# A change to a kernel

A Trainium2 kernel in raw Bass. Each change is traced through the code before it is run; then its result is given, and at the end why.

## The inputs

From the reference program:

~~~python
kernel_name = 'mk_adaln_attn_ffn_d1_seqx_r8_8cbaf1'
~~~

The reference program's inputs, by name, type and shape:

~~~text
x: float32 [128, 32, 256]
itok_B_0_7: int32 [128]
itok_B_1_198: int32 [128]
L0_cond_weights: float32 [8, 32, 32]
L0_attn_wq: float32 [256, 256]
L0_attn_wk: float32 [256, 256]
L0_attn_wv: float32 [256, 256]
L0_attn_wp: float32 [256, 256]
L0_cond2_weights: float32 [200, 32, 32]
L0_ffn_router_w: float32 [256, 16]
L0_ffn_gate_w: float32 [16, 256, 96]
L0_ffn_up_w: float32 [16, 256, 96]
L0_ffn_down_w: float32 [16, 96, 256]
~~~

## The kernel

This version passes the check below. Parts that the changes do not touch are left out, as marked.

~~~python
import concourse.bass as bass
from concourse import mybir
from contextlib import ExitStack
P = 128
BATCH, SEQ, D = 128, 32, 256
TOKENS = BATCH * SEQ
TILES = TOKENS // P
TG = 4
GROUPS = TILES // TG
GT = TG * P
BT = P // SEQ
KC = D // P
# ... lines 13 to 16 left out
E, F, TOPK = 16, 96, 2
ROW = D + 2
PITCH = TOKENS + P
EXPERT_TILES = (TOKENS * TOPK + E * (P - 1)) // P + 1
LAG = 3
DEEP = 8
# ... lines 23 to 28 stand in the diff
Y_ROWS = TOKENS * TOPK
fp32 = mybir.dt.float32
bf16 = mybir.dt.bfloat16
i32 = mybir.dt.int32
# ... lines 33 to 35 left out
AX = mybir.AxisListType
# ... lines 37 to 39 left out
def build_in(ctx, nc, x, sub, cond, w_mix1, wq, wk, wv, wp, w_mix2, w_router, w_gate, w_up, w_down, out):
    def sb(name, shape, dt=fp32):
        return ctx.enter_context(nc.sbuf_tensor(name, shape, dt))
    def sem(name):
        return ctx.enter_context(nc.semaphore(name))
# ... lines 45 to 48 left out
    X = sb("X", [P, TILES, D])
# ... lines 50 to 57 left out
    bd2 = [sb(f"bd2_{i}", [P, TG, BT, SEQ]) for i in range(2)]
# ... lines 59 to 63 left out
    am = sb("am", [P, 4])
# ... lines 65 to 67 left out
    rw = sb("rw", [P, KC, E])
    ident = sb("ident", [P, P])
    ident_b = sb("ident_b", [P, P], bf16)
    ones = sb("ones", [P, P])
# ... lines 72 to 77 stand in the diff
    half = sb("half", [P, 2, TG])
    expert_no = sb("expert_no", [P, E])
    cen = sb("cen", [P, 2, TG, D])
    o_sb = cen[:, 1]
    stats = sb("stats", [P, 2, TG, 6])
    mv = sb("mv", [P, 2, TG, 2])
# ... lines 84 to 90 stand in the diff
    s1 = step_of[:, 0, :]
# ... lines 92 to 98 stand in the diff
    s_row = sb("s_row", [P, GT])
    qT = [sb(f"qT{i}", [P, KC, GT]) for i in range(2)]
    kT = sb("kT", [P, KC, GT])
    v_sb = sb("v_sb", [P, TG, H, VW])
    sc = [sb(f"sc{i}", [P, H, SEQ]) for i in range(2)]
    mx = [sb(f"mx{i}", [P, H]) for i in range(2)]
    pr = [sb(f"pr{i}", [P, SLOTS, SLOTS, SEQ]) for i in range(2)]
    pT = [sb(f"pT{i}", [P, SLOTS, P]) for i in range(2)]
# ... lines 107 to 124 stand in the diff
    posf = sb("posf", [P, TG, TOPK])
    posi = sb("posi", [P, TG, TOPK], i32)
    GU_WORDS, DW_WORDS, PAD_WORDS = KC * E * 2 * F, E * D, PADS * ROW
# ... lines 128 to 140 left out
    eighth = sb("eighth", [P, E])
# ... lines 142 to 154 left out
    expert_of = sb("expert_of", [P, EXPERT_TILES + DEEP], i32)
    bank = [ctx.enter_context(nc.psum_tensor(f"bank{i}", [P, 512], fp32)) for i in range(8)]
    ps_a, ps_q, ps_k, ps_pt, ps_o, ps_c = bank[0], bank[1], bank[2], bank[5], bank[6], bank[7]
    ps_s = [bank[3], bank[4]]
    ps_h = [ps_c, ps_a]
    ids_in, w_in, rw_in = sem("ids_in"), sem("w_in"), sem("rw_in")
    mix_got, mix_put, mix_in = [[sem(f"{n}{i}") for i in range(m)] for n, m in (("mix_got", 2), ("mix_put", 3), ("mix_in", 3))]
    x_in = [sem("x_in0"), sem("x_in1")]
# ... lines 163 to 177 stand in the diff
    y_put = [sem(f"y_put{i}") for i in range(DEEP)]
    xeT_ready, xeT_copied, gu_ready, silu_ok, hh_ok, hhT_ready, hhT_copied, ye_ready, ye_copied = [
        sem(n) for n in ("xeT_ready", "xeT_copied", "gu_ready", "silu_ok", "hh_ok", "hhT_ready", "hhT_copied", "ye_ready", "ye_copied")]
    fin_in = [sem(f"fin_in{i}") for i in range(FIN)]
    passed = sem("passed")
    pair_ok, fin_ok, out_put = sem("pair_ok"), sem("fin_ok"), sem("out_put")
    def wait(eng, s, g, per_group, nth, lag=0):
# ... lines 185 to 198 stand in the diff
    def both_of(a, c):
        if a is None and c is None:
            return None
        return slice(0 if a is not None else 1, 2 if c is not None else 1)
    def stand(eng):
        eng.sem_inc(passed, 1)
    def since(eng, s, k, ago, first=1):
        if isinstance(k, int) and k < ago:
            return
        eng.wait_ge(s, k - ago + first)
    def tiles(eng, step, begin=None):
# ... lines 210 to 238 left out
    with nc.Block() as block:
        @block.sync
        def _(sp):
# ... lines 242 to 286 left out
            def iteration(it, a, b, c, d, par):
                spread_k(a, par)
                spread_v(a)
                if isinstance(it, int) and it == 0:
                    zero_kx1()
# ... lines 292 to 309 left out
            def first_rows(i):
# ... lines 311 to 314 left out
                if isinstance(i, int) and i == 0:
                    sp.wait_ge(scattered, 16 * TOPK * TILES)
                    sp.wait_ge(padded, 16)
                return [sp.snap(r, donate=True, min_val=0, max_val=E * PITCH - P) for r in rows]
            def load_rows(k, j, i, row):
# ... lines 320 to 322 left out
                sp.dma_start(xe[j], routed[bass.ds(row[j], P), :]).then_inc(xe_in[j], 16)
# ... lines 324 to 326 left out
            def load_pair(q, j, i):
                wait(sp, fin_ok, q, 1, 1, lag=FIN)
                sp.dma_start(fin[j], y_v[:, bass.ds(q * TF, TF), :, :]).then_inc(fin_in[j], 16)
# ... lines 330 to 332 left out
        def _(pool):
            g_ = nc.gpsimd
            g_.iota(pad_no[:, :], [[1, PADS]], base=Y_ROWS, channel_multiplier=0, allow_small_or_imprecise_dtypes=True)
            g_.iota(pad_at[:, 0:1], [[0, 1]], base=0, channel_multiplier=PADS, allow_small_or_imprecise_dtypes=True)
# ... lines 337 to 347 stand in the diff
            g_.affine_select(out=seen[:, :, :], in_=seen[:, :, :], compare_op=ALU.is_ge, fill=0.0, base=0, pattern=[[-SEQ, BT], [-1, SEQ]], channel_multiplier=1)
            g_.affine_select(out=own[:, :], in_=own[:, :], compare_op=ALU.is_ge, fill=0.0, base=0, pattern=[[-SEQ, BT]], channel_multiplier=1)
            g_.affine_select(out=eighth[:, :], in_=eighth[:, :], compare_op=ALU.is_ge, fill=0.0, base=0, pattern=[[-(P // E), E]], channel_multiplier=1)
# ... lines 351 to 354 left out
            g_.tensor_copy(ident_b[:, :], ident[:, :]).then_inc(const_ok, 1)
            pool.wait_ge(ids_in, 32)
            for i, table in enumerate((w_mix1, w_mix2)):
                g_.indirect_dma_start(mix_rows[i], None, table.rearrange("s c d -> s (c d)"),
                                      bass.IndirectOffsetOnAxis(ap=ids[:, i:i + 1], axis=0)).then_inc(mix_got[i], 16)
            g_.memset(mix[0][:, :, :], 0.0).then_inc(mixz_ok, 1)
# ... lines 361 to 363 left out
            def spread(dst, i, g):
                src = mix[i][:, bass.ds(g * TG, TG), :].unsqueeze(2).to_broadcast([P, TG, BT, SEQ])
                return g_.tensor_tensor(dst[:, :, :, :], src, own[:, :].unsqueeze(1).unsqueeze(3).to_broadcast([P, TG, BT, SEQ]), ALU.mult)
            def spread1(g, par):
                if g is not None:
                    wait(pool, y_ready, g, 2, 2, lag=2)
# ... lines 370 to 414 left out
            def iteration(it, a, b, c, d, par):
                spread2(c, par)
                scatter(d, 0)
                rstd_(it, both_of(a, c))
                sub_max(b, 0)
                zero_pad(it)
                scatter(d, 1)
                diag_(a)
                next_spread1(a, par)
                put_pad(it)
                scatter(d, 2)
                sub_max(b, 1)
                scatter(d, 3)
                sub_max(b, 2)
                sub_max(b, 3)
            def without_a(it, a, b, c, d, par):
# ... lines 431 to 440 left out
            def without_b(it, a, b, c, d, par):
# ... lines 442 to 459 left out
            def add_pair(q, j, i):
                pool.wait_ge(fin_in[j], 16 * i + 16)
                g_.tensor_tensor(fin[j][:, :, 0, :], fin[j][:, :, 0, :], fin[j][:, :, 1, :], ALU.add).then_inc(pair_ok, 1)
            parts(pool, add_pair)
        @block.scalar
        def _(act):
            a_ = nc.scalar
            a_.memzero(kx[0][:, :, :, :]).then_inc(zero0_ok, 1)
            act.wait_ge(wT_ps, 1)
            for i in range(2):
                a_.activation(wT[:, 2 * i:2 * i + 2, :, :], ps_s[i][:, :].bitcast(bf16).rearrange("p (w c o) -> p w c o", w=2, c=KC), ACT.Copy).then_inc(wT_ok, 1)
            def centre(it, a):
# ... lines 472 to 493 stand in the diff
                wait(act, srow_ready, g, 1, 1)
                wait(act, k_scaled, g, 2, 2, lag=1)
                a_.activation(s_row[:, :], ps_a[:, :], ACT.Copy).then_inc(srow_copied, 1)
            def copy_q(g, par, cc):
                if g is None:
                    return
                wait(act, q_ready, g, 2, cc + 1)
                wait(act, sc_ready, g, TG, TG, lag=2)
                a_.activation(qT[par][:, cc, :], ps_q[:, :], ACT.Copy).then_inc(q_copied, 1)
            def copy_v(g, n):
                if g is None:
                    return
                wait(act, v_ready, g, 2, n + 1)
                wait(act, s1_ok, g, 1, 1)
                wait(act, v_put, g, 16, 16, lag=1)
                src = (ps_q, ps_k)[n]
# ... lines 510 to 513 left out
            def exp_(g, t):
                if g is None:
                    return
                wait(act, sub_ok, g, TG, t + 1)
                if t >= 2:
                    wait(act, pT_ready, g, TG, t - 1)
                else:
                    wait(act, pT_ready, g, TG, TG + t - 1, lag=1)
                a_.activation(pr[t % 2][:, :, :, :].rearrange("p c s j -> p s c j"),
                              sc[t % 2][:, :, :].rearrange("p (s c) j -> p s c j", c=SLOTS), ACT.Exp).then_inc(exp_ok, 1)
            def copy_pT(g, t):
                if g is None:
                    return
                wait(act, pT_ready, g, TG, t + 1)
                if t >= 2:
                    wait(act, o_ready, g, TG, t - 1)
                else:
                    wait(act, o_ready, g, TG, TG + t - 1, lag=1)
                a_.activation(pT[t % 2][:, :, :], ps_pt[:, :].rearrange("p (c i) -> p c i", c=SLOTS), ACT.Copy).then_inc(pT_copied, 1)
            def copy_h(g, n):
                if g is None:
                    return
# ... lines 536 to 614 stand in the diff
                    since(act, gu_ready, k, 2)
                    a_.activation(xeT[j % 2], bank[j % 2][:, 0:D].rearrange("p (c t) -> p c t", c=KC), ACT.Copy).then_inc(xeT_copied, 1)
                if not (isinstance(k, int) and not 1 <= k <= EXPERT_TILES):
# ... lines 618 to 620 left out
                    a_.activation(sg[n], bank[2 + n][:, 0:F], ACT.Silu).then_inc(silu_ok, 1)
                if not (isinstance(k, int) and k < 3):
# ... lines 623 to 625 left out
                    a_.activation(ye[n], bank[6 + n % 2][:, 0:D], ACT.Copy).then_inc(ye_copied, 1)
            tiles(act, step)
            def put_out(q, j, i):
                wait(act, fin_ok, q, 1, 1)
                act.dma_start(out_v[:, bass.ds(q * TF, TF), :], X[:, bass.ds(q * TF, TF), :]).then_inc(out_put, 16)
            parts(act, put_out)
        @block.vector
        def _(dve):
            v = nc.vector
            dve.wait_ge(w_in, 64)
            v.tensor_reduce(wabs[:, :], w_nat[:, :, :, :], AX.XY, ALU.add, apply_absolute_value=True).then_inc(wabs_ok, 1)
# ... lines 637 to 649 left out
            dve.wait_ge(const_ok, 1)
# ... lines 651 to 655 left out
            def stats1(g, n):
                if g is None:
                    return
                wait(dve, y_ready, g, 2, n + 1)
                for t in (2 * n, 2 * n + 1):
                    v.bn_stats(stats[:, 0, t, :], (ps_q, ps_k)[n][:, (t % 2) * D:(t % 2 + 1) * D])
            def moments(it, a, c):
                which = both_of(a, c)
# ... lines 664 to 666 left out
                for n in range(which.start, which.stop):
                    for t in range(TG):
                        v.bn_aggr(mv[:, n, t, :], stats[:, n, t, :])
# ... lines 670 to 709 stand in the diff
                wait(dve, k_ready, g, 2, cc + 1)
                wait(dve, srow_copied, g, 1, 1)
                wait(dve, kx_in, g, 16 * HC, 16 * HC, lag=1)
                v.tensor_tensor(kT[:, cc, :], ps_k[:, :], s_row[:, :], ALU.mult).then_inc(k_scaled, 1)
            def scale_scores(g, par, t):
# ... lines 715 to 719 left out
                else:
                    wait(dve, exp_ok, g, TG, TG + t - 1, lag=1)
                v.scalar_tensor_tensor(out=sc[t % 2][:, :, :], in0=ps_s[t % 2][:, :].rearrange("p (h j) -> p h j", j=SEQ), scalar=s_qk[par][:, t:t + 1],
                                       in1=causal[:, :].unsqueeze(1).to_broadcast([P, H, SEQ]), op0=ALU.mult, op1=ALU.add).then_inc(sc_scaled, 1)
                dve.drain()
                v.tensor_reduce(mx[t % 2][:, :], sc[t % 2][:, :, :], AX.X, ALU.max).then_inc(mx_ok, 1)
            def norm_o(g, t):
                if g is None:
# ... lines 728 to 734 stand in the diff
                v.reciprocal(rs[:, :], o[:, :, HD])
                dve.drain()
                v.tensor_tensor(o_sb[:, t, :].rearrange("p (h r) -> p h r", r=HD), o[:, :, 0:HD], rs[:, :].unsqueeze(2).to_broadcast([P, H, HD]),
                                ALU.mult).then_inc(o_ok, 1)
                dve.drain()
                v.bn_stats(stats[:, 1, t, :], o_sb[:, t, :])
            def residual(g, n):
                if g is None:
                    return
                wait(dve, proj_ready, g, 2, n + 1)
                for k in range(2):
                    t = 2 * n + k
                    xt = X[:, bass.ds(g * TG + t, 1), :].rearrange("p o d -> p (o d)")
                    last = v.scalar_tensor_tensor(out=xt, in0=ps_h[n][:, k * D:(k + 1) * D], scalar=s_p[:, t:t + 1], in1=xt, op0=ALU.mult, op1=ALU.add)
                last.then_inc(x1_ok, 1)
            def route(g):
# ... lines 751 to 782 stand in the diff
                wait(dve, rank_ready, g, 1, 1)
                v.tensor_tensor(pos[:, :, :], ps_a[:, 0:TG * E].rearrange("p (t e) -> p t e", e=E),
                                filled[:, :].unsqueeze(1).to_broadcast([P, TG, E]), ALU.add)
                dve.drain()
                v.tensor_tensor(filled[:, :], filled[:, :], ps_a[:, TG * E:(TG + 1) * E], ALU.add).then_inc(rank_used, 1)
# ... lines 788 to 791 left out
                v.tensor_copy(posi[:, :, :], posf[:, :, :]).then_inc(pos_ok, 1)
            def iteration(it, a, b, c, d, par):
                place(d)
                stats1(a, 0)
                stats1(a, 1)
                moments(it, a, c)
                scale_scores(b, 1 - par, 0)
                quantise(it, a, c, par)
                scale_scores(b, 1 - par, 1)
                scale_scores(b, 1 - par, 2)
                residual(c, 0)
                residual(c, 1)
                norm_o(b, 0)
                scale_scores(b, 1 - par, 3)
                scale_k(a, 0)
                norm_o(b, 1)
                scale_k(a, 1)
                norm_o(b, 2)
                route(c)
                choose(c)
                norm_o(b, 3)
            def without_a(it, a, b, c, d, par):
# ... lines 814 to 828 left out
            def without_b(it, a, b, c, d, par):
# ... lines 830 to 903 left out
        def _(pe):
            t_ = nc.tensor
            pe.wait_ge(wabs_ok, 1)
            pe.wait_ge(const_ok, 1)
            t_.matmul(bank[0][:, 0:4], ones[:, :], wabs[:, :], start=True, stop=True).then_inc(am_sum, 1)
            def transpose_w():
                pe.wait_ge(am_ok, 1)
                for i in range(4):
                    ps = ps_s[i // 2][:, :].bitcast(bf16).rearrange("p (w c o) -> p w c o", w=2, c=KC)
# ... lines 913 to 916 left out
            def mix1(g, par, n):
# ... lines 918 to 925 left out
                wait(pe, v_copied, g, 2, n + 1, lag=1)
                for k in range(2):
                    t = 2 * n + k
# ... lines 929 to 954 stand in the diff
                    last = t_.matmul(ps[:, :], wT[:, w, c, cc * P:(cc + 1) * P], xq[:, c, :], start=(c == 0), stop=(c == KC - 1))
                last.then_inc(done, 1)
            def project_qk(g, cc):
                if g is None:
# ... lines 959 to 968 stand in the diff
                    wait(pe, k_scaled, g, 2, 1)
                project_T(g, 1, cc, ps_k, k_ready)
            def project_v(g, n):
# ... lines 972 to 981 left out
                last.then_inc(v_ready, 1)
            def scores(g, par, t):
# ... lines 984 to 990 left out
                else:
                    wait(pe, sc_scaled, g, TG, TG + t - 1, lag=1)
# ... lines 993 to 998 left out
            def transpose_p(g, t):
# ... lines 1000 to 1004 left out
                else:
                    wait(pe, pT_copied, g, TG, TG, lag=1)
# ... lines 1007 to 1009 left out
            def attend(g, par, t):
# ... lines 1011 to 1013 left out
                if t == 0:
                    wait(pe, vx_in, g, 16 * SLOTS, 16 * SLOTS)
                    wait(pe, o_ok, g, TG, TG, lag=1)
# ... lines 1017 to 1021 left out
                        last = t_.matmul(o[b * SEQ:(b + 1) * SEQ, :, c, :], pT[t % 2][:, c, b * SEQ:(b + 1) * SEQ],
                                         vx[:, t * BT + b, :, c * VW:(c + 1) * VW], start=True, stop=True)
                last.then_inc(o_ready, 1)
            def project_o(g, n):
# ... lines 1026 to 1032 stand in the diff
                    wait(pe, srow_copied, g, 1, 3)
                for k in range(2):
                    t = 2 * n + k
                    for c in range(KC):
                        last = t_.matmul(ps_h[n][:, k * D:(k + 1) * D], oq[:, c, t * P:(t + 1) * P], wT[:, 3, c, :], start=(c == 0), stop=(c == KC - 1))
                last.then_inc(proj_ready, 1)
            def mix2(g, par, n):
# ... lines 1040 to 1059 stand in the diff
                    return
# ... lines 1061 to 1085 stand in the diff
                t_.matmul(ps_a[:, 0:TG * E], before[:, :], m, start=False, stop=True, skip_group_check=True)
                for k in range(TG):
                    last = t_.matmul(ps_a[:, TG * E:(TG + 1) * E], ones_b[:, :], m[:, k * E:(k + 1) * E], start=(k == 0), stop=(k == TG - 1), skip_group_check=True)
                last.then_inc(rank_ready, 1)
            def iteration(it, a, b, c, d, par):
                mix1(a, par, 0)
                mix1(a, par, 1)
                if isinstance(it, int) and it == 0:
                    transpose_w()
                rank(d)
                scores(b, 1 - par, 0)
                scores(b, 1 - par, 1)
# ... lines 1098 to 1122 stand in the diff
            def without_a(it, a, b, c, d, par):
                rank(d)
                scores(b, 1 - par, 0)
# ... lines 1126 to 1160 stand in the diff
            def experts_of(i):
                experts = registers(pe, "expert", DEEP + 2, i)
                if isinstance(i, int) and i >= EXPERT_TILES // DEEP:
# ... lines 1164 to 1207 left out
~~~

## The check

Each version is built for the chip and then run in the instruction-level simulator with its race detector on. The run must end, and the outputs must be finite and agree with the reference within bounds. A version can fail by a data race, a semaphore race, a deadlock, NaN or inf, wrong values, a read of memory that it has not written, or a refusal by the build. The simulator fills memory that was never written with NaN and refuses most reads of bytes that still belong to an earlier tile.

## Change 1, to the kernel above

~~~diff
--- before.py
+++ after.py
@@ -23,6 +23,7 @@
 TF, FIN = 2, 4
 PADS = 16
 EPS = 1e-5
+AMAX_MIN = 1e-5 * EPS ** 0.5
 MAGIC = 1.5 * 2.0 ** 23
 QMAX = 127.0
 NEG = -1e30
@@ -72,6 +73,7 @@
     ones_b = sb("ones_b", [P, P], bf16)
     before = sb("before", [P, P], bf16)
     zeros = sb("zeros", [P, GT])
+    warm = sb("warm", [P, 1])
     causal = sb("causal", [P, SEQ])
     seen = sb("seen", [P, BT, SEQ])
     own = sb("own", [P, BT])
@@ -84,7 +86,6 @@
     veps = sb("veps", [P, 2, TG])
     rstd = sb("rstd", [P, 2, TG])
     amax = sb("amax", [P, 2, TG])
-    inv = sb("inv", [P, 2, TG])
     mul = sb("mul", [P, 2, TG])
     nmean = sb("nmean", [P, 2, TG])
     step_of = sb("step_of", [P, 2, TG])
@@ -92,7 +93,6 @@
     s_qk = [sb(f"s_qk{i}", [P, TG]) for i in range(2)]
     s_v = sb("s_v", [P, TG])
     s_p = sb("s_p", [P, TG])
-    qn = sb("qn", [P, 2, TG, D], bf16)
     diag = sb("diag", [P, TG, P])
     xq = sb("xq", [P, KC, GT], bf16)
     oq = sb("oq", [P, KC, GT], bf16)
@@ -107,18 +107,13 @@
     rs = sb("rs", [P, H])
     hrow = sb("hrow", [P, TG, TOPK, ROW])
     hT = sb("hT", [P, KC, GT])
-    scT = sb("scT", [E, GT])
-    rmax = sb("rmax", [P, TG])
-    rsub = sb("rsub", [P, TG, E])
-    rexp = sb("rexp", [P, TG, E])
     top = sb("top", [P, TG, 8])
     topi = sb("topi", [P, TG, 8], u32)
-    topf = sb("topf", [P, TG, TOPK])
+    second = sb("second", [P, TG])
+    ratio = sb("ratio", [P, TG])
     hot = sb("hot", [P, TG, TOPK, E])
     both = sb("both", [P, TG, E], bf16)
     den = sb("den", [P, TG])
-    deni = sb("deni", [P, TG])
-    dest = sb("dest", [P, TG, TOPK])
     filled = sb("filled", [P, E])
     pos = sb("pos", [P, TG, E])
     posh = sb("posh", [P, TG, TOPK, E])
@@ -163,15 +158,15 @@
     const_ok, mixz_ok, zero0_ok, zero1_ok = sem("const_ok"), sem("mixz_ok"), sem("zero0_ok"), sem("zero1_ok")
     wabs_ok, am_sum, am_ok, wT_ps, wT_ok = [sem(n) for n in ("wabs_ok", "am_sum", "am_ok", "wT_ps", "wT_ok")]
     bd1_ok, bd2_ok = sem("bd1_ok"), sem("bd2_ok")
-    y_ready, var_ok, rstd_ok, centred, s1_ok, z1_ok, z2_ok, q1_ok, q2_ok = [sem(n) for n in ("y_ready", "var_ok", "rstd_ok", "centred", "s1_ok", "z1_ok", "z2_ok", "q1_ok", "q2_ok")]
+    y_ready, var_ok, rstd_ok, centred, o_centred, mul_ok, s1_ok, z1_ok, z2_ok = [sem(n) for n in ("y_ready", "var_ok", "rstd_ok", "centred", "o_centred", "mul_ok", "s1_ok", "z1_ok", "z2_ok")]
     diag_ok, xqT_ready, xqT_copied, srow_ready, srow_copied = [sem(n) for n in ("diag_ok", "xqT_ready", "xqT_copied", "srow_ready", "srow_copied")]
     q_ready, q_copied, k_ready, k_scaled, v_ready, v_copied = [sem(n) for n in ("q_ready", "q_copied", "k_ready", "k_scaled", "v_ready", "v_copied")]
     kx_in, v_put, vx_in = sem("kx_in"), sem("v_put"), sem("vx_in")
     sc_ready, sc_scaled, mx_ok, sub_ok, exp_ok = [sem(n) for n in ("sc_ready", "sc_scaled", "mx_ok", "sub_ok", "exp_ok")]
     pT_ready, pT_copied, o_ready, o_ok = [sem(n) for n in ("pT_ready", "pT_copied", "o_ready", "o_ok")]
     oqT_ready, oqT_copied, proj_ready, x1_ok, h_ready, h_copied = [sem(n) for n in ("oqT_ready", "oqT_copied", "proj_ready", "x1_ok", "h_ready", "h_copied")]
-    hT_ready, hT_copied, scT_ready, scT_copied, rt_ready, rsub_ok, rexp_ok, both_ok, rank_ready, rank_used, pos_ok, scattered = [
-        sem(n) for n in ("hT_ready", "hT_copied", "scT_ready", "scT_copied", "rt_ready", "rsub_ok", "rexp_ok", "both_ok", "rank_ready", "rank_used", "pos_ok", "scattered")]
+    hT_ready, hT_copied, rt_ready, second_ok, rt_read, ratio_ok, both_ok, rank_ready, rank_used, pos_ok, scattered = [
+        sem(n) for n in ("hT_ready", "hT_copied", "rt_ready", "second_ok", "rt_read", "ratio_ok", "both_ok", "rank_ready", "rank_used", "pos_ok", "scattered")]
     gu_in, dw_in, pad_ok, padi_ok, padded, first_row_ok, expert_ok = [
         sem(n) for n in ("gu_in", "dw_in", "pad_ok", "padi_ok", "padded", "first_row_ok", "expert_ok")]
     xe_in = [sem(f"xe_in{i}") for i in range(DEEP)]
@@ -185,14 +180,18 @@
         if isinstance(g, int) and g < lag:
             return
         eng.wait_ge(s, (g - lag) * per_group + nth)
-    def pipeline(eng, iteration, without_a, without_b):
+    def pipeline(eng, iteration, without_a, without_b, looped=True):
         iteration(0, 0, None, None, None, 0)
         iteration(1, 1, 0, None, None, 1)
         iteration(2, 2, 1, 0, None, 0)
         iteration(3, 3, 2, 1, 0, 1)
-        with eng.Fori(2, GROUPS // 2) as i:
-            iteration(2 * i, 2 * i, 2 * i - 1, 2 * i - 2, 2 * i - 3, 0)
-            iteration(2 * i + 1, 2 * i + 1, 2 * i, 2 * i - 1, 2 * i - 2, 1)
+        if looped:
+            with eng.Fori(2, GROUPS // 2) as i:
+                iteration(2 * i, 2 * i, 2 * i - 1, 2 * i - 2, 2 * i - 3, 0)
+                iteration(2 * i + 1, 2 * i + 1, 2 * i, 2 * i - 1, 2 * i - 2, 1)
+        else:
+            for n in range(4, GROUPS):
+                iteration(n, n, n - 1, n - 2, n - 3, n % 2)
         without_a(GROUPS, None, GROUPS - 1, GROUPS - 2, GROUPS - 3, 0)
         without_b(GROUPS + 1, None, None, GROUPS - 1, GROUPS - 2, 1)
         without_b(GROUPS + 2, None, None, None, GROUPS - 1, 0)
@@ -337,11 +336,11 @@
             g_.iota(tile_no[:, :], [[1, EXPERT_TILES]], base=0, channel_multiplier=0, allow_small_or_imprecise_dtypes=True)
             g_.memset(cum[0][:, :], 0.0)
             g_.memset(cum[1][:, :], 0.0)
-            for t_, v_ in ((eighth, 1.0), (expert_of, 0), (zeros, 0.0), (ident, 0.0), (ones, 1.0), (ones_b, 1.0), (before, 1.0), (seen, 1.0), (own, 1.0), (half, -0.5)):
+            for t_, v_ in ((eighth, 1.0), (expert_of, 0), (zeros, 0.0), (warm, 0.0), (ident, 0.0), (ones, 1.0), (ones_b, 1.0), (before, 1.0), (seen, 1.0), (own, 1.0), (half, -0.5)):
                 g_.memset(t_[tuple([slice(None)] * len(t_.shape))], v_)
             g_.iota(expert_no[:, :], [[1, E]], base=0, channel_multiplier=0, allow_small_or_imprecise_dtypes=True)
             g_.iota(filled[:, :], [[PITCH, E]], base=0, channel_multiplier=0, allow_small_or_imprecise_dtypes=True)
-            g_.iota(dest[:, :, :], [[TOPK * P, TG], [1, TOPK]], base=-TOPK * GT, channel_multiplier=TOPK, allow_small_or_imprecise_dtypes=True)
+            g_.iota(hrow[:, :, :, D], [[TOPK * P, TG], [1, TOPK]], base=-TOPK * GT, channel_multiplier=TOPK, allow_small_or_imprecise_dtypes=True)
             pool.drain()
             g_.affine_select(out=ident[:, :], in_=ident[:, :], compare_op=ALU.not_equal, fill=1.0, base=0, pattern=[[-1, P]], channel_multiplier=1)
             g_.affine_select(out=before[:, :], in_=before[:, :], compare_op=ALU.is_gt, fill=0.0, base=0, pattern=[[1, P]], channel_multiplier=-1)
@@ -472,22 +471,30 @@
                 if a is None:
                     return
                 wait(act, var_ok, it, 1, 1)
-                wait(act, z1_ok, a, 1, 1, lag=1)
+                wait(act, xqT_ready, a, 2, 2, lag=1)
                 for t in range(TG):
                     last = a_.activation(cen[:, 0, t, :], (ps_q, ps_k)[t // 2][:, (t % 2) * D:(t % 2 + 1) * D], ACT.Identity, bias=nmean[:, 0, t:t + 1])
                 last.then_inc(centred, 1)
-            def whole(g, n, z_ok, read, done):
-                if g is None:
-                    return
-                wait(act, z_ok, g, 1, 1)
-                wait(act, read, g, 1, 1, lag=1)
-                a_.activation(qn[:, n, :, :], cen[:, n, :, :], ACT.Copy, bias=-MAGIC).then_inc(done, 1)
-            def copy_T(g, ready, dst, src, free, per, done):
-                if g is None:
-                    return
-                wait(act, ready, g, 1, 1)
-                wait(act, free, g, per, per, lag=1)
-                a_.activation(dst[:, :, :], src[:, :].bitcast(bf16).rearrange("p (c t) -> p c t", c=KC), ACT.Copy).then_inc(done, 1)
+            def centre_o(it, c):
+                if c is None:
+                    return
+                wait(act, var_ok, it, 1, 1)
+                for t in range(TG):
+                    last = a_.activation(cen[:, 1, t, :], cen[:, 1, t, :], ACT.Identity, bias=nmean[:, 1, t:t + 1])
+                last.then_inc(o_centred, 1)
+            def round_o(it, c):
+                if c is None:
+                    return
+                wait(act, mul_ok, it, 1, 1)
+                for t in range(TG):
+                    last = a_.activation(cen[:, 1, t, :], cen[:, 1, t, :], ACT.Copy, bias=MAGIC, scale=mul[:, 1, t:t + 1])
+                last.then_inc(z2_ok, 1)
+            def copy_T(g, n, ready, dst, src, free, done):
+                if g is None:
+                    return
+                wait(act, ready, g, 2, n + 1)
+                wait(act, free, g, 2, 2, lag=1)
+                a_.activation(dst[:, n, :], src[n][:, :], ACT.Copy, bias=-MAGIC).then_inc(done, 1)
             def copy_srow(g):
                 if g is None:
                     return
@@ -536,79 +543,80 @@
                 wait(act, h_ready, g, 2, n + 1)
                 wait(act, scattered, g, 16 * TG * TOPK, 16 * TG * TOPK, lag=1)
                 for k in range(TOPK):
-                    last = a_.activation(hrow[:, 2 * n:2 * n + 2, k, 0:D], ps_h[n][:, :].rearrange("p (t d) -> p t d", t=2), ACT.Copy)
+                    last = a_.activation(hrow[:, 2 * n:2 * n + 2, k, 0:D], ps_a[:, :].rearrange("p (t d) -> p t d", t=2), ACT.Copy)
                 last.then_inc(h_copied, 1)
             def copy_hT(g, n):
                 if g is None:
                     return
                 wait(act, hT_ready, g, 2, n + 1)
-                wait(act, scT_ready, g, 1, 1, lag=1)
+                wait(act, rt_ready, g, 1, 1, lag=1)
                 a_.activation(hT[:, :, 2 * n * P:(2 * n + 2) * P], ps_h[n][:, :].rearrange("p (c t) -> p c t", c=KC), ACT.Copy).then_inc(hT_copied, 1)
-            def copy_scT(g):
-                if g is None:
-                    return
-                wait(act, scT_ready, g, 1, 1)
-                wait(act, rt_ready, g, 1, 1, lag=1)
-                a_.activation(scT[:, :], ps_c[0:E, :], ACT.Copy).then_inc(scT_copied, 1)
             def exp_router(g):
                 if g is None:
                     return
-                wait(act, rsub_ok, g, 1, 1)
-                a_.activation(rexp[:, :, :], rsub[:, :, :], ACT.Exp).then_inc(rexp_ok, 1)
+                wait(act, second_ok, g, 1, 1)
+                a_.activation(ratio[:, :], second[:, :], ACT.Exp).then_inc(ratio_ok, 1)
+            def copy_x(g, n):
+                copy_T(g, n, xqT_ready, xq, (ps_q, ps_k), v_ready, xqT_copied)
+            def copy_o(g, n):
+                copy_T(g, n, oqT_ready, oq, ps_h, proj_ready, oqT_copied)
             def iteration(it, a, b, c, d, par):
                 centre(it, a)
+                centre_o(it, c)
                 exp_(b, 0)
                 copy_pT(b, 0)
-                whole(a, 0, z1_ok, xqT_ready, q1_ok)
-                whole(c, 1, z2_ok, oqT_ready, q2_ok)
-                copy_T(a, xqT_ready, xq, ps_a, v_ready, 2, xqT_copied)
-                copy_T(c, oqT_ready, oq, ps_c, proj_ready, 2, oqT_copied)
+                round_o(it, c)
+                copy_x(a, 0)
+                copy_x(a, 1)
+                copy_o(c, 0)
+                copy_o(c, 1)
                 exp_(b, 1)
                 copy_srow(a)
                 copy_pT(b, 1)
                 exp_(b, 2)
                 copy_q(a, par, 0)
+                copy_hT(c, 0)
+                copy_hT(c, 1)
+                copy_pT(b, 2)
+                exp_(b, 3)
                 copy_h(c, 0)
+                copy_q(a, par, 1)
                 copy_h(c, 1)
-                copy_pT(b, 2)
-                copy_hT(c, 0)
-                exp_(b, 3)
-                copy_hT(c, 1)
-                copy_scT(c)
-                copy_q(a, par, 1)
                 copy_pT(b, 3)
                 exp_router(c)
                 copy_v(a, 0)
                 copy_v(a, 1)
             def without_a(it, a, b, c, d, par):
+                centre_o(it, c)
                 exp_(b, 0)
-                whole(c, 1, z2_ok, oqT_ready, q2_ok)
-                copy_T(c, oqT_ready, oq, ps_c, proj_ready, 2, oqT_copied)
+                round_o(it, c)
+                copy_o(c, 0)
+                copy_o(c, 1)
                 copy_pT(b, 0)
                 exp_(b, 1)
                 exp_(b, 2)
                 copy_pT(b, 1)
-                copy_h(c, 0)
-                copy_h(c, 1)
-                copy_pT(b, 2)
                 copy_hT(c, 0)
                 copy_hT(c, 1)
+                copy_pT(b, 2)
+                copy_h(c, 0)
                 exp_(b, 3)
-                copy_scT(c)
+                copy_h(c, 1)
                 copy_pT(b, 3)
                 exp_router(c)
             def without_b(it, a, b, c, d, par):
-                whole(c, 1, z2_ok, oqT_ready, q2_ok)
-                copy_T(c, oqT_ready, oq, ps_c, proj_ready, 2, oqT_copied)
+                centre_o(it, c)
+                round_o(it, c)
+                copy_o(c, 0)
+                copy_o(c, 1)
+                copy_hT(c, 0)
+                copy_hT(c, 1)
                 copy_h(c, 0)
                 copy_h(c, 1)
-                copy_hT(c, 0)
-                copy_hT(c, 1)
-                copy_scT(c)
                 exp_router(c)
             pipeline(act, iteration, without_a, without_b)
-            act.wait_ge(both_ok, GROUPS)
-            a_.activation(rsub[:, 0, 0:1], rsub[:, 0, 0:1], ACT.Silu)
+            act.wait_ge(const_ok, 1)
+            a_.activation(warm[:, :], warm[:, :], ACT.Silu)
             def step(k, j, i, _):
                 if not (isinstance(k, int) and k >= EXPERT_TILES):
                     since(act, xeT_ready, k, 0)
@@ -670,40 +678,38 @@
                 dve.drain()
                 v.tensor_scalar(nmean[:, which, :], mv[:, which, :, 0], -1.0, None, ALU.mult)
                 v.tensor_scalar(veps[:, which, :], mv[:, which, :, 1], EPS, None, ALU.add).then_inc(var_ok, 1)
-                if c is not None:
-                    for t in range(TG):
-                        v.tensor_scalar(cen[:, 1, t, :], cen[:, 1, t, :], mv[:, 1, t, 0:1], None, ALU.subtract)
             def quantise(it, a, c, par):
                 which = both_of(a, c)
                 if which is None:
                     return
                 if a is not None:
                     wait(dve, centred, a, 1, 1)
+                    v.tensor_reduce(amax[:, 0, :], cen[:, 0, :, :], AX.X, ALU.max, apply_absolute_value=True)
+                if c is not None:
+                    wait(dve, o_centred, c, 1, 1)
+                    v.tensor_reduce(amax[:, 1, :], cen[:, 1, :, :], AX.X, ALU.max, apply_absolute_value=True)
+                dve.drain()
+                v.tensor_scalar(amax[:, which, :], amax[:, which, :], AMAX_MIN, 1.0 / QMAX, ALU.max, ALU.mult)
+                dve.drain()
+                v.reciprocal(mul[:, which, :], amax[:, which, :]).then_inc(mul_ok, 1)
+                wait(dve, rstd_ok, it, 1, 1)
+                if a is not None:
                     wait(dve, diag_ok, a, 1, 1, lag=1)
                     wait(dve, v_copied, a, 2, 2, lag=1)
-                    stand(dve)
-                dve.drain()
-                v.tensor_reduce(amax[:, which, :], cen[:, which, :, :], AX.X, ALU.max, apply_absolute_value=True)
-                wait(dve, rstd_ok, it, 1, 1)
                 stand(dve)
                 dve.drain()
-                v.tensor_tensor(amax[:, which, :], amax[:, which, :], rstd[:, which, :], ALU.mult)
-                dve.drain()
-                v.tensor_scalar(step_of[:, which, :], amax[:, which, :], 1e-5, 1.0 / QMAX, ALU.max, ALU.mult)
-                dve.drain()
-                v.reciprocal(inv[:, which, :], step_of[:, which, :])
-                if c is not None:
-                    v.tensor_scalar(s_p[:, :], step_of[:, 1, :], am[:, 3:4], None, ALU.mult)
+                v.tensor_tensor(step_of[:, which, :], amax[:, which, :], rstd[:, which, :], ALU.mult)
+                if a is not None:
+                    for t in range(TG):
+                        last = v.tensor_scalar(cen[:, 0, t, :], cen[:, 0, t, :], mul[:, 0, t:t + 1], MAGIC, ALU.mult, ALU.add)
+                    last.then_inc(z1_ok, 1)
+                dve.drain()
                 if a is not None:
                     v.tensor_scalar(s_qk[par][:, :], s1, c_qk[:, 0:1], None, ALU.mult)
                     v.tensor_scalar(s_v[:, :], s1, am[:, 2:3], None, ALU.mult).then_inc(s1_ok, 1)
-                dve.drain()
-                v.tensor_tensor(mul[:, which, :], inv[:, which, :], rstd[:, which, :], ALU.mult)
-                dve.drain()
-                for n in range(which.start, which.stop):
-                    for t in range(TG):
-                        last = v.tensor_scalar(cen[:, n, t, :], cen[:, n, t, :], mul[:, n, t:t + 1], MAGIC, ALU.mult, ALU.add)
-                    last.then_inc((z1_ok, z2_ok)[n], 1)
+                if c is not None:
+                    v.tensor_scalar(s_p[:, :], step_of[:, 1, :], am[:, 3:4], None, ALU.mult)
+                dve.drain()
             def scale_k(g, cc):
                 if g is None:
                     return
@@ -728,7 +734,7 @@
                     return
                 wait(dve, o_ready, g, TG, t + 1)
                 if t == 0:
-                    wait(dve, q2_ok, g, 1, 1, lag=1)
+                    wait(dve, oqT_ready, g, 2, 2, lag=1)
                     if not (isinstance(g, int) and g < 1):
                         stand(dve)
                 o = ps_o[:, 0:H * VW].rearrange("p (h r) -> p h r", r=VW)
@@ -751,32 +757,30 @@
                 if g is None:
                     return
                 wait(dve, rt_ready, g, 1, 1)
-                logits = ps_c[:, 0:TG * E].rearrange("p (t e) -> p t e", e=E)
-                v.tensor_reduce(rmax[:, :], logits, AX.X, ALU.max)
-                dve.drain()
-                v.tensor_tensor(rsub[:, :, :], logits, rmax[:, :].unsqueeze(2).to_broadcast([P, TG, E]), ALU.subtract).then_inc(rsub_ok, 1)
+                stand(dve)
+                for t in range(TG):
+                    v.max(top[:, t, :], ps_c[:, t * E:(t + 1) * E])
+                dve.drain()
+                v.tensor_tensor(second[:, :], top[:, :, 1], top[:, :, 0], ALU.subtract).then_inc(second_ok, 1)
+                for t in range(TG):
+                    last = v.max_index(topi[:, t, :], top[:, t, :], ps_c[:, t * E:(t + 1) * E])
+                last.then_inc(rt_read, 1)
+                dve.drain()
+                v.tensor_tensor(hot[:, :, :, :], expert_no[:, :].unsqueeze(1).unsqueeze(1).to_broadcast([P, TG, TOPK, E]),
+                                topi[:, :, 0:TOPK].unsqueeze(3).to_broadcast([P, TG, TOPK, E]), ALU.is_equal)
+                dve.drain()
+                v.tensor_tensor(both[:, :, :], hot[:, :, 0, :], hot[:, :, 1, :], ALU.add).then_inc(both_ok, 1)
             def choose(g):
                 if g is None:
                     return
-                wait(dve, rexp_ok, g, 1, 1)
-                v.tensor_scalar(dest[:, :, :], dest[:, :, :], float(TOPK * GT), None, ALU.add)
-                for t in range(TG):
-                    v.max(top[:, t, :], rexp[:, t, :])
-                dve.drain()
-                for t in range(TG):
-                    v.max_index(topi[:, t, :], top[:, t, :], rexp[:, t, :])
-                v.tensor_tensor(den[:, :], top[:, :, 0], top[:, :, 1], ALU.add)
-                dve.drain()
-                v.tensor_copy(topf[:, :, :], topi[:, :, 0:TOPK])
-                v.reciprocal(deni[:, :], den[:, :])
-                dve.drain()
-                v.tensor_tensor(hot[:, :, :, :], expert_no[:, :].unsqueeze(1).unsqueeze(1).to_broadcast([P, TG, TOPK, E]),
-                                topf[:, :, :].unsqueeze(3).to_broadcast([P, TG, TOPK, E]), ALU.is_equal)
+                wait(dve, ratio_ok, g, 1, 1)
+                v.tensor_scalar(den[:, :], ratio[:, :], 1.0, None, ALU.add)
                 wait(dve, scattered, g, 16 * TG * TOPK, 16 * TG * TOPK, lag=1)
-                v.tensor_tensor(hrow[:, :, :, D + 1], top[:, :, 0:TOPK], deni[:, :].unsqueeze(2).to_broadcast([P, TG, TOPK]), ALU.mult)
-                v.tensor_copy(hrow[:, :, :, D], dest[:, :, :])
-                dve.drain()
-                v.tensor_tensor(both[:, :, :], hot[:, :, 0, :], hot[:, :, 1, :], ALU.add).then_inc(both_ok, 1)
+                v.tensor_scalar(hrow[:, :, :, D], hrow[:, :, :, D], float(TOPK * GT), None, ALU.add)
+                dve.drain()
+                v.reciprocal(hrow[:, :, 0, D + 1], den[:, :])
+                dve.drain()
+                v.tensor_tensor(hrow[:, :, 1, D + 1], ratio[:, :], hrow[:, :, 0, D + 1], ALU.mult)
             def place(g):
                 if g is None:
                     return
@@ -929,26 +933,32 @@
                     last = t_.matmul((ps_q, ps_k)[n][:, k * D:(k + 1) * D], bd1[par][:, t, :, :].rearrange("p b d -> p (b d)"),
                                      X[:, bass.ds(g * TG + t, 1), :].rearrange("p o d -> p (o d)"), start=True, stop=True)
                 last.then_inc(y_ready, 1)
-            def transpose_q(g, n, q_ok, dst, done):
-                if g is None:
-                    return
-                wait(pe, q_ok, g, 1, 1)
-                if n == 0:
-                    wait(pe, srow_copied, g, 1, 1, lag=1)
-                    wait(pe, rank_used, g, 1, 1, lag=3)
-                else:
-                    wait(pe, rsub_ok, g, 1, 1, lag=1)
+            def transpose_x(g):
+                if g is None:
+                    return
+                wait(pe, z1_ok, g, 1, 1)
+                for c in range(KC):
+                    for t in range(TG):
+                        last = t_.transpose((ps_q, ps_k)[c][:, t * P:(t + 1) * P], cen[:, 0, t, c * P:(c + 1) * P], ident[:, :])
+                    last.then_inc(xqT_ready, 1)
+            def transpose_o(g):
+                if g is None:
+                    return
+                wait(pe, z2_ok, g, 1, 1)
+                wait(pe, rt_read, g, 1, 1, lag=1)
+                wait(pe, rank_used, g, 1, 1, lag=1)
                 stand(pe)
-                ps = dst[:, :].bitcast(bf16).rearrange("p (c t) -> p c t", c=KC)
-                for t in range(TG):
-                    for c in range(KC):
-                        last = t_.transpose(ps[:, c, t * P:(t + 1) * P], qn[:, n, t, c * P:(c + 1) * P], ident_b[:, :])
-                last.then_inc(done, 1)
-            def spread_s(g):
+                for c in range(KC):
+                    for t in range(TG):
+                        last = t_.transpose(ps_h[c][:, t * P:(t + 1) * P], cen[:, 1, t, c * P:(c + 1) * P], ident[:, :])
+                    last.then_inc(oqT_ready, 1)
+            def spread_s(g, c):
                 if g is None:
                     return
                 wait(pe, diag_ok, g, 1, 1)
-                wait(pe, xqT_copied, g, 1, 1)
+                if c is not None:
+                    wait(pe, oqT_copied, c, 2, 2)
+                    stand(pe)
                 t_.matmul(ps_a[:, :], ones[:, :], diag[:, :, :].rearrange("p t q -> p (t q)"), start=True, stop=True).then_inc(srow_ready, 1)
             def project_T(g, w, cc, ps, done):
                 for c in range(KC):
@@ -959,10 +969,8 @@
                     return
                 if isinstance(g, int) and g == 0:
                     pe.wait_ge(wT_ok, 2)
-                wait(pe, xqT_copied, g, 1, 1)
-                if cc == 0:
-                    wait(pe, centred, g, 1, 1)
-                else:
+                wait(pe, xqT_copied, g, 2, 2)
+                if cc == 1:
                     wait(pe, q_copied, g, 2, 1)
                 project_T(g, 0, cc, ps_q, q_ready)
                 if cc == 1:
@@ -1026,7 +1034,7 @@
                 if g is None:
                     return
                 if n == 0:
-                    wait(pe, oqT_copied, g, 1, 1)
+                    wait(pe, oqT_copied, g, 2, 2)
                 elif isinstance(g, int):
                     pe.wait_ge(srow_copied, min(g + 3, GROUPS))
                 else:
@@ -1040,20 +1048,26 @@
                 if g is None:
                     return
                 if n == 0:
+                    wait(pe, hT_copied, g, 2, 2)
+                else:
+                    wait(pe, h_copied, g, 2, 1)
+                for k in range(2):
+                    t = 2 * n + k
+                    last = t_.matmul(ps_a[:, k * D:(k + 1) * D], bd2[par][:, t, :, :].rearrange("p b d -> p (b d)"),
+                                     X[:, bass.ds(g * TG + t, 1), :].rearrange("p o d -> p (o d)"), start=True, stop=True)
+                last.then_inc(h_ready, 1)
+            def mix2_T(g, par, n):
+                if g is None:
+                    return
+                if n == 0:
                     wait(pe, bd2_ok, g, 1, 1)
                 wait(pe, x1_ok, g, 2, n + 1)
                 for k in range(2):
                     t = 2 * n + k
-                    last = t_.matmul(ps_h[n][:, k * D:(k + 1) * D], bd2[par][:, t, :, :].rearrange("p b d -> p (b d)"),
-                                     X[:, bass.ds(g * TG + t, 1), :].rearrange("p o d -> p (o d)"), start=True, stop=True)
-                last.then_inc(h_ready, 1)
-            def transpose_h(g, n):
-                if g is None:
-                    return
-                wait(pe, h_copied, g, 2, n + 1)
-                for k in range(2):
                     for c in range(KC):
-                        last = t_.transpose(ps_h[n][:, (c * 2 + k) * P:(c * 2 + k + 1) * P], hrow[:, 2 * n + k, 0, c * P:(c + 1) * P], ident[:, :])
+                        last = t_.matmul(ps_h[n][:, (c * 2 + k) * P:(c * 2 + k + 1) * P],
+                                         X[:, g * TG + t, c * P:(c + 1) * P],
+                                         bd2[par][:, t, :, :].rearrange("p b d -> p (b d)"), start=True, stop=True)
                 last.then_inc(hT_ready, 1)
             def router(g):
                 if g is None:
@@ -1061,25 +1075,15 @@
                 if isinstance(g, int) and g == 0:
                     pe.wait_ge(rw_in, 16)
                 wait(pe, hT_copied, g, 2, 2)
-                for c in range(KC):
-                    last = t_.matmul(ps_c[0:E, :], rw[:, c, :], hT[:, c, :], start=(c == 0), stop=(c == KC - 1))
-                last.then_inc(scT_ready, 1)
-            def logits(g):
-                if g is None:
-                    return
-                wait(pe, scT_copied, g, 1, 1)
-                stand(pe)
                 for t in range(TG):
-                    last = t_.transpose(ps_c[:, t * E:(t + 1) * E], scT[:, t * P:(t + 1) * P], ident[0:E, 0:E])
+                    for c in range(KC):
+                        last = t_.matmul(ps_c[:, t * E:(t + 1) * E], hT[:, c, t * P:(t + 1) * P], rw[:, c, :], start=(c == 0), stop=(c == KC - 1))
                 last.then_inc(rt_ready, 1)
             def rank(g):
                 if g is None:
                     return
                 wait(pe, both_ok, g, 1, 1)
-                if not isinstance(g, int):
-                    wait(pe, srow_copied, g, 1, 3)
-                else:
-                    pe.wait_ge(srow_copied, min(g + 3, GROUPS))
+                wait(pe, h_copied, g, 2, 2)
                 m = both[:, :, :].rearrange("p t e -> p (t e)")
                 for k in range(1, TG):
                     t_.matmul(ps_a[:, k * E:TG * E], ones_b[:, :], m[:, 0:(TG - k) * E], start=(k == 1), stop=False, skip_group_check=True)
@@ -1098,25 +1102,24 @@
                 transpose_p(b, 0)
                 scores(b, 1 - par, 2)
                 attend(b, 1 - par, 0)
-                transpose_q(a, 0, q1_ok, ps_a, xqT_ready)
-                transpose_q(c, 1, q2_ok, ps_c, oqT_ready)
+                transpose_x(a)
+                transpose_o(c)
                 scores(b, 1 - par, 3)
-                spread_s(a)
+                spread_s(a, c)
                 project_o(c, 0)
                 transpose_p(b, 1)
                 project_o(c, 1)
                 project_qk(a, 0)
-                mix2(c, par, 0)
-                mix2(c, par, 1)
+                mix2_T(c, par, 0)
+                mix2_T(c, par, 1)
                 attend(b, 1 - par, 1)
                 transpose_p(b, 2)
-                transpose_h(c, 0)
-                transpose_h(c, 1)
+                router(c)
+                mix2(c, par, 0)
                 project_qk(a, 1)
                 attend(b, 1 - par, 2)
-                router(c)
                 transpose_p(b, 3)
-                logits(c)
+                mix2(c, par, 1)
                 project_v(a, 0)
                 project_v(a, 1)
                 attend(b, 1 - par, 3)
@@ -1126,35 +1129,33 @@
                 scores(b, 1 - par, 1)
                 scores(b, 1 - par, 2)
                 transpose_p(b, 0)
-                transpose_q(c, 1, q2_ok, ps_c, oqT_ready)
+                transpose_o(c)
                 project_o(c, 0)
                 scores(b, 1 - par, 3)
                 project_o(c, 1)
                 attend(b, 1 - par, 0)
                 transpose_p(b, 1)
-                mix2(c, par, 0)
-                mix2(c, par, 1)
+                mix2_T(c, par, 0)
+                mix2_T(c, par, 1)
                 attend(b, 1 - par, 1)
                 transpose_p(b, 2)
-                transpose_h(c, 0)
-                transpose_h(c, 1)
+                router(c)
                 attend(b, 1 - par, 2)
-                router(c)
+                mix2(c, par, 0)
                 transpose_p(b, 3)
-                logits(c)
+                mix2(c, par, 1)
                 attend(b, 1 - par, 3)
             def without_b(it, a, b, c, d, par):
                 rank(d)
-                transpose_q(c, 1, q2_ok, ps_c, oqT_ready)
+                transpose_o(c)
                 project_o(c, 0)
                 project_o(c, 1)
+                mix2_T(c, par, 0)
+                mix2_T(c, par, 1)
+                router(c)
                 mix2(c, par, 0)
                 mix2(c, par, 1)
-                transpose_h(c, 0)
-                transpose_h(c, 1)
-                router(c)
-                logits(c)
-            pipeline(pe, iteration, without_a, without_b)
+            pipeline(pe, iteration, without_a, without_b, looped=False)
             pe.wait_ge(gu_in, 16 * 8)
             pe.wait_ge(dw_in, 16 * 2)
             pe.wait_ge(expert_ok, 1)
~~~

### Trace

1. Hunks in order.
- Constants: `AMAX_MIN` added. SBUF: `warm` added; `inv`, `qn`, `scT`, `rmax`, `rsub`, `rexp`, `topf`, `deni`, `dest` go; `second`, `ratio` come. Space shrinks.
- Semaphores: `o_centred`, `mul_ok`, `second_ok`, `rt_read`, `ratio_ok` in; `q1_ok`, `q2_ok`, `scT_*`, `rsub_ok`, `rexp_ok` out.
- `pipeline` gets `looped`; PE unrolls groups 4 to GROUPS-1 (GROUPS = 16).
- Pool setup: memset of `warm`, iota into `hrow[:, :, :, D]`.
- ACT: `centre_o`, `round_o`, new `copy_T`, `copy_h` from `ps_a`, `exp_router` on [P, TG], new order.
- DVE: `moments`, `quantise`, `norm_o` wait, `route`, `choose`.
- PE: `transpose_x`, `transpose_o`, `spread_s`, `project_qk`, `mix2_T`, `mix2`, `router`, `rank`, new order.

2. Arithmetic of the quantiser. `amax` becomes max(|cen|, AMAX_MIN)/127 and `mul` its reciprocal; `step_of` = `amax`·`rstd`. Before, the multiplier was rstd divided by the step, the same quotient. The floor differs only for nearly constant rows: 1e-5·sqrt(EPS) times at most 1/sqrt(EPS) is 1e-5. The values q + MAGIC are now transposed in fp32 and `copy_T` subtracts MAGIC into bf16; each is an integer near 1.5·2^23, exact through an identity product. `round_o` uses one fused multiply-add, as the Trainium skill's ScalarE page says, so at most rare half-way cases move. A [P, 1] scale and an immediate bias are operands that the page gives an ACTIVATE.

3. `mul_ok` and `o_centred` counts. `quantise` increments `mul_ok` once for each `it` whose `which` is not None: it = 0 to 17. `round_o` waits `it + 1`: at it = 2 it wants 3, given by its 0, 1, 2; at it = 17 it wants 18. `o_centred` goes by c: c + 1 after `centre_o(c)`. At it = 18 both a and c are None and no one waits. Counts agree.

4. Could `cen[:, 1]` be raced between ACT and DVE? `norm_o` writes it; `var_ok` comes later on DVE after drains; `centre_o` waits `var_ok`; DVE reduces after `o_centred`; `round_o` waits `mul_ok`, which follows that reduce and two drains; PE waits `z2_ok`; the next `norm_o(b, 0)` waits `wait(dve, oqT_ready, g, 2, 2, lag=1)` with b - 1 = c, so both halves were read. Each edge is printed. `nmean` is rewritten in the next `moments`, after `quantise` waited `centred` and `o_centred`. `mul[:, 1]` is rewritten next iteration, after `residual` waited `proj_ready`, which lies behind `z2_ok`.

5. `cen[:, 0]`: `centre(a)` waits `xqT_ready` at 2(a-1)+2 = 2a, so the fp32 transposes have finished reading. `transpose_x` overwrites `ps_q`, `ps_k`: `z1_ok` follows DVE's wait on `centred` and its own `stats1`, so both readers are done. `project_qk(a, 0)` lost its wait on `centred`, but `xqT_copied` at 2a+2 implies it. `step_of` is written after the waits on `diag_ok` (Pool reader) and `s_v` after `v_copied`.

6. Bank 0 (`ps_a` = `ps_h[1]`), middle trip a=5, c=3, d=2. `rank(2)` waits `h_copied` 6, so the `mix2` output is read. `place(2)` reads and raises `rank_used` to 3; `transpose_o(3)` waits `rank_used` 3. `copy_o` reads; `spread_s(5, 3)` waits `oqT_copied` 8. `project_o(3, 1)` waits `srow_copied` min(6, 16) = 6, which is group 5's. `residual` raises `x1_ok` to 8; `mix2_T(3, 1)` waits 8. `mix2(3, 0)` waits `hT_copied` 8; `mix2(3, 1)` waits `h_copied` 7. Every overwrite follows its reader.

7. First trips, where c is None: may `spread_s(1)` overwrite group 0's row before `copy_srow(0)` reads it? The old wait on `srow_copied` lag 1 is gone. In trip 0 `project_qk(0, 1)` waits `k_scaled` 1, and `scale_k(0, 0)` waits `srow_copied` 1. PE has therefore passed it. For `spread_s(0)`, the `am_sum` product is behind `transpose_w`'s `am_ok`. At it = 17, `project_o(15, 1)` waits min(18, 16) = 16, which is reached.

8. Bank 7 (`ps_c`): `router(c)` waits `hT_copied` 2c+2; DVE `max` and `max_index` read it and the last one raises `rt_read`; `transpose_o(c+1)` waits `rt_read` c+1. Four router groups share the bank, but each opens after the preceding one ends, so the PSUM page's clearing of written bits spoils no open sum.

9. Shapes. `mix2_T`: stationary X [128 tokens, 128 features], moving `bd2` [128, 128], giving features × tokens at column (c·2+k)·128; `copy_hT` reads "(c t)" with 256 tokens per c. They match. `X[:, g * TG + t, ...]` needs an int g; PE alone uses it and PE is unrolled, with parity n % 2 equal to the loop's 0, 1. Router output is tokens × 16, the layout `route` reads.

10. Routing. top-2 logits give ratio = exp(l1 - l0), weights 1/(1+ratio) and ratio/(1+ratio): the old quotient. `hot` compares fp32 with u32 `topi`; the Vector page says integers are converted, and 0 to 15 is exact. `max` and `max_index` take a single PSUM tensor each. Drains separate every dependent pair, including `den` to `reciprocal` and the weight of slot 0 to slot 1.

11. `hrow[:, :, :, D]` is now the counter itself. Pool's iota starts it at -1024 + ...; DVE waits `const_ok`; `choose(0)` adds 1024. Later additions wait `scattered` lag 1. `copy_h` writes only 0:D. Scatter reads ACT's columns: `h_copied` → `rank` → `rank_ready` → `place` → `pos_ok` orders them. `both` is rewritten in `route(c)` after `place(c-1)` waited `rank_ready`. `second` is rewritten after `ratio_ok`.

12. Deadlock, steady trip. ACT passes `copy_x`, `copy_o` once `z1_ok` and `z2_ok` exist; these need early DVE and Pool work and ACT's own `centre`, `centre_o` and `round_o`, which come before the copies. ACT `copy_hT` needs `mix2_T`, which PE issues before `attend(1)`. `copy_pT(2)` needs `transpose_p(2)`, before `router`. `copy_h(c, 0)` comes before `copy_q(a, 1)`, matching PE's `mix2(0)` then `project_qk(1)`. `exp_(b, 3)` needs `scale_scores(3)`, behind `residual(c, 1)` and `norm_o(b, 0)`, all already fed. `mix2(1)` follows `transpose_p(3)`, whose `exp_ok` precedes `copy_h(c, 1)`. `route` sits after `norm_o(2)`, fed by `attend(2)`. No cycle. In `without_a` PE has `mix2(0)`, `transpose_p(3)`, `mix2(1)` against ACT `copy_h(0)`, `exp_(3)`, `copy_h(1)`: consistent. DVE's order there is left out.

13. `warm`: Pool's memset precedes `const_ok` on Pool, and ACT waits `const_ok` before the Silu.

14. Weighing: no fault appears. The riskiest new access is `spread_s` into bank 0 without a direct wait on `srow_copied`; `wait(dve, srow_copied, g, 1, 1)` in `scale_k`, through `k_scaled`, closes it. Remaining doubt lies with the builder's view of `Copy` with a pointer scale and the mixed-dtype compare. The forecast is a pass.

Verdict before the run: it passes the check (chance of passing: 82 in 100).

### Result

The version passed the check. It also gave the right result on a Trainium2 chip.

## Why change 1 passed

A near version failed with a data race:

~~~text
PsumBankConflict: PSUM bank conflict (core 0): Activation READ(bank0) and the earlier PE WRITE(bank0) both use PSUM bank 0, partitions 0-31, and nothing orders them: the earlier instruction is PE instruction #1497 and engine Activation is only synchronized with PE instructions through #1489.
Prior Instruction I-5250 :  PE Matmult out=[dt.float32@bank0_set+64:[[512, 128], [1, 16]]] in=[dt.bfloat16@both_set+48:[[64, 128], [1, 16]], dt.bfloat16@ones_b_set:[[128, 128], [1, 128]]] start_tensor_calc=False stop_tensor_calc=True tile_size=(128, 128) tile_position=(0, 0)  update:S[rank_ready]++1
[cut]
~~~

From that version to this one:

~~~diff
--- before.py
+++ after.py
@@ -74,4 +74,5 @@
     before = sb("before", [P, P], bf16)
     zeros = sb("zeros", [P, GT])
+    warm = sb("warm", [P, 1])
     causal = sb("causal", [P, SEQ])
     seen = sb("seen", [P, BT, SEQ])
@@ -336,5 +337,5 @@
             g_.memset(cum[0][:, :], 0.0)
             g_.memset(cum[1][:, :], 0.0)
-            for t_, v_ in ((eighth, 1.0), (expert_of, 0), (zeros, 0.0), (ident, 0.0), (ones, 1.0), (ones_b, 1.0), (before, 1.0), (seen, 1.0), (own, 1.0), (half, -0.5)):
+            for t_, v_ in ((eighth, 1.0), (expert_of, 0), (zeros, 0.0), (warm, 0.0), (ident, 0.0), (ones, 1.0), (ones_b, 1.0), (before, 1.0), (seen, 1.0), (own, 1.0), (half, -0.5)):
                 g_.memset(t_[tuple([slice(None)] * len(t_.shape))], v_)
             g_.iota(expert_no[:, :], [[1, E]], base=0, channel_multiplier=0, allow_small_or_imprecise_dtypes=True)
@@ -615,6 +616,6 @@
                 exp_router(c)
             pipeline(act, iteration, without_a, without_b)
-            act.wait_ge(both_ok, GROUPS)
-            a_.activation(ratio[:, 0:1], ratio[:, 0:1], ACT.Silu)
+            act.wait_ge(const_ok, 1)
+            a_.activation(warm[:, :], warm[:, :], ACT.Silu)
             def step(k, j, i, _):
                 if not (isinstance(k, int) and k >= EXPERT_TILES):
@@ -1083,8 +1084,5 @@
                     return
                 wait(pe, both_ok, g, 1, 1)
-                if not isinstance(g, int):
-                    wait(pe, srow_copied, g, 1, 3)
-                else:
-                    pe.wait_ge(srow_copied, min(g + 3, GROUPS))
+                wait(pe, h_copied, g, 2, 2)
                 m = both[:, :, :].rearrange("p t e -> p (t e)")
                 for k in range(1, TG):
~~~

Bank 0 is where it could break. `copy_h` now reads `ps_a` on ACT for both halves (before, only its second half did, as `ps_h[1]`), and `rank` later writes the same bank. The deciding line is in `rank`: `wait(pe, h_copied, g, 2, 2)`, value 2g+2, so both reads of group g are over.

The near version had only the `srow_copied` wait there. Its message names a PE write at bank0+64 from `both`+48 that raises `rank_ready`, the last product of `rank`, against an ACT read of bank 0 that nothing orders. The message does not name that read; it is likely `copy_h(7, 1)` in the drain. There `without_b` issues `mix2(c, par, 1)` and the next call starts with `rank(d)`. The old wait asks min(7+3, 8) = 8, long met, and `both_ok` now comes from `route`, which needs no ACT `copy_h`. `rank` issues 3+1+4 = 8 products, which fits 1497 − 1489 = 8.

In the kernel before the change, PE had itself waited `h_copied` at 2g+2 in `transpose_h(g, 1)`, and `choose` raised `both_ok` after `rexp_ok`, with `exp_router` after `copy_h` on ACT, so `rank` needed no `h_copied` wait of its own.

The rule is the PSUM page's: two engines on one bank and quadrant need ordering. The message applies it.

The trace in hindsight. The forecast was right. Step 6 decided it: "`rank(2)` waits `h_copied` 6, so the `mix2` output is read".

Step 1 is false: "GROUPS = 16". TOKENS is 128·32 = 4096, TILES is 32 and GROUPS is 8. Step 3's "it = 0 to 17" is 0 to 9, its "at it = 17 it wants 18" is at 9 wanting 10, and its "At it = 18" is 10. Step 7's "`project_o(15, 1)` waits min(18, 16) = 16" at 17 is `project_o(7, 1)` at 9, waiting min(10, 8) = 8. Step 6's "min(6, 16)" is min(6, 8), still 6.

Step 12 admits left-out DVE order; step 5's "Pool reader" rests on the left-out `diag_`. The build and run settle step 14's doubts on the `Copy` scale and the mixed-dtype compare.

To carry over. When a semaphore's increment moves earlier, or a reader moves to another PSUM bank, list each wait that ordered the bank's next writer only through the old chain, and check it in the drain calls, where little other work stands between.
